# A change to a kernel

A Trainium2 kernel in raw Bass for eight cores. Each change is traced through the code before it is run; then its result is given, and at the end why.

## The inputs

From the reference program:

~~~python
kernel_name = 'mk_decoder_preln_d2_seqx_r8_5d44d4'
~~~

The reference program's inputs, by name, type and shape, before any split over the cores:

~~~text
x: float32 [128, 64, 128]
ctx_1024: float32 [128, 64, 128]
L0_attn_Wq: float32 [128, 128]
L0_attn_Wk: float32 [128, 128]
L0_attn_Wv: float32 [128, 128]
L0_attn_Wo: float32 [128, 128]
L0_xattn_igate_w: float32 [8, 384]
L0_xattn_igate_b: float32 [8]
L0_xattn_fgate_w: float32 [8, 384]
L0_xattn_fgate_b: float32 [8]
L0_xattn_ln_scale: float32 [128]
L0_ffn_gate_w: float32 [8, 128]
L0_ffn_W1: float32 [8, 192, 128]
L0_ffn_W2: float32 [8, 128, 96]
L0_ffn_Ws1: float32 [384, 128]
L0_ffn_Ws2: float32 [128, 192]
L1_attn_ln_gamma: float32 [128]
L1_attn_ln_beta: float32 [128]
L1_attn_Wq: float32 [128, 128]
L1_attn_bq: float32 [128]
L1_attn_Wk: float32 [128, 128]
L1_attn_bk: float32 [128]
L1_attn_Wv: float32 [128, 128]
L1_attn_bv: float32 [128]
L1_attn_Wo: float32 [128, 128]
L1_attn_bo: float32 [128]
L1_xattn_Wq: float32 [128, 128]
L1_xattn_bq: float32 [128]
L1_xattn_Wk: float32 [128, 128]
L1_xattn_bk: float32 [128]
L1_xattn_Wv: float32 [128, 128]
L1_xattn_bv: float32 [128]
L1_xattn_Wo: float32 [128, 128]
L1_xattn_bo: float32 [128]
L1_ffn_wg1: float32 [128, 32]
L1_ffn_bg1: float32 [32]
L1_ffn_wg2: float32 [32, 40]
L1_ffn_bg2: float32 [40]
L1_ffn_We: float32 [20, 128, 128]
L1_ffn_be: float32 [20, 128]
~~~

## The kernel

This version passes the check below. Parts that the changes do not touch are left out, as marked.

~~~python
import concourse.bass as bass
from concourse import mybir
from contextlib import ExitStack
fp32 = mybir.dt.float32
bf16 = mybir.dt.bfloat16
ALU = mybir.AluOpType
ACT = mybir.ActivationFunctionType
AX = mybir.AxisListType
CORES = 8
P = 128
SEQ = 64
BPT = P // SEQ
D = 128
LN_EPS = 1e-5
TG = 2
NB = TG * BPT
TOK = TG * P
WARM_START = 16
def only(n, count):
    return (n,) if 0 <= n < count else ()
class Stage:
    pass
class Bank:
    def __init__(self, ap):
        self.ap, self.left = ap, None
    def claim(self, pe):
        if self.left:
            pe.wait_ge(*self.left)
class Idle:
    def __init__(self, g):
        self.zeros, self.set = g.sb("idle_zeros", [P, P], bf16), g.sem("idle_set")
    def setup_pool(self, pool):
        pool.memset(self.zeros[:, :], 0.0).then_inc(self.set, 1)
    def work(self, pe, bank, count):
        if count:
            bank.claim(pe)
        for _ in range(count):
            pe.matmul(bank.ap, self.zeros[:, :], self.zeros[:, :].unsqueeze(1).to_broadcast([P, 4, P]), start=True, stop=True)
class Tables:
    EXP_LN, SILU, GELU = "natural_log_exp_and_others", "silu_and_others", "gelu_and_others"
# ... lines 41 to 46 left out
class LayerNorm:
    def __init__(self, g, name, tiles, by_pool=(), twice=False):
# ... lines 49 to 57 left out
        self.step, self.root_step = g.sem(name + "_step"), g.sem(name + "_root_step")
# ... lines 59 to 69 left out
    def roots(self, act, first):
        q = slice(first, first + TG)
        while self.rooted in self.by_pool:
            self.rooted += 1
        self.tables.use(act, Tables.EXP_LN)
        act.wait_ge(self.step, 2 * TG * (self.rooted + 1))
        act.activation(self.log[:, 0, q], self.mv[:, q, 1], ACT.Ln, bias=self.eps[:, 0:1]).then_inc(self.root_step, 1)
        if self.twice:
            act.activation(self.log[:, 1, q], self.mv[:, q, 1], ACT.Ln, bias=self.eps[:, 1:2], scale=1.0 + LN_EPS).then_inc(self.root_step, 1)
        act.wait_ge(self.root_step, self.steps_before(self.rooted) + self.roots_of)
        act.activation(self.rstd[:, :, q], self.log[:, :, q], ACT.Exp, scale=-0.5).then_inc(self.root_step, 1)
        self.rooted += 1
    def powers(self, pool, first, call):
        q = slice(first, first + TG)
        v = self.v
        step = self.steps_before(call)
# ... lines 86 to 98 left out
    def scale(self, n):
# ... lines 100 to 102 left out
def linear_attention(g):
    HD = 8
    NH = D // HD
    KVW = D + NH
    EVERY = 2
    NORM, PROJECT, ROPE, SUMS, OUT, WEIGH, FINAL, ADD = 1, 2, 3, 4, 5, 6, 7, 8
    N = g.tiles // TG
# ... lines 110 to 119 left out
    qT = g.sb("la_qT", [D, TOK])
    kvm = g.sb("la_kvm", [D, TG, BPT, KVW])
    den = g.sb("la_den", [P, TG, NH])
    at = g.sb("la_at", [P, TG, D])
# ... lines 124 to 128 left out
    xnT_ps, qT_ps, y_ps = (b.ap[:, 0:TOK] for b in (xnT_b, qT_b, y_b))
    o_ps = o_b.ap[:, 0:TG * KVW].rearrange("p (t n) -> p t n", t=TG)
    (ones_set, xn_done, xnT_ready, xnT_done, qkv_done, rope_ab, rope_sum, v_done, qk_done, kv_sum, kvm_done, qT_ready,
     qT_done, o_done, den_step, at_done, atT_ready, atT_done, y_done, x_new) = (
# ... lines 133 to 137 left out
    s.added = lambda j: EVERY * j + ADD
    def group(t, lag):
        return only((t - lag) // EVERY, N) if (t - lag) % EVERY == 0 else ()
# ... lines 141 to 217 left out
    def act(act, t):
# ... lines 219 to 242 left out
        for j in group(t, ROPE):
# ... lines 244 to 247 left out
            for h in range(BPT):
                r = slice(SEQ * h, SEQ * h + SEQ)
                act.activation(vo[r, :, h, 0:D], qkv_ps[r, :, 2 * D:3 * D], ACT.Copy).then_inc(v_done, 1)
    def pool(pool, t):
        normalise(pool, t, range(BY_DVE, N))
        for j in group(t, ROPE):
# ... lines 254 to 256 left out
            pool.tensor_tensor(av, av, bv[:, :, ::-1], ALU.add).then_inc(rope_sum, 1)
    def dve(dve, t):
        for j in group(t, ADD):
            rows = g.x[:, TG * j:TG * j + TG, :]
            dve.wait_ge(y_done, j + 1)
            dve.tensor_tensor(rows, rows, y_ps.rearrange("p (t d) -> p t d", t=TG), ALU.add).then_inc(x_new, 1)
        for j in group(t, WEIGH):
# ... lines 264 to 266 left out
            dve.tensor_scalar(den[:, :, :], o_ps[:, :, D:KVW], 1e-6, None, ALU.add).then_inc(den_step, 1)
# ... lines 268 to 270 left out
            dve.tensor_tensor(at[:, :, :].rearrange("p t (h e) -> p t h e", h=NH),
                              o_ps[:, :, 0:D].rearrange("p t (h e) -> p t h e", h=NH),
                              den[:, :, :].unsqueeze(3).to_broadcast([P, TG, NH, HD]), ALU.mult).then_inc(at_done, 1)
# ... lines 274 to 277 left out
        for j in group(t, ROPE):
# ... lines 279 to 283 left out
            for to, angles in ((ra, rope_c), (rb, rope_s)):
                dve.tensor_tensor(to[:, :, :], qkv_ps[:, :, 0:2 * D], angles[:, :].unsqueeze(1).to_broadcast([P, TG, 2 * D]),
                                  ALU.mult).then_inc(rope_ab, 1)
        for j in group(t, OUT):
            dve.wait_ge(kv_sum, j + 1)
            if j >= 1:
                dve.wait_ge(o_done, j)
            dve.tensor_tensor(kvm[:, :, :, :], kv_ps, kv_mask[:, :].unsqueeze(1).unsqueeze(1).to_broadcast([D, TG, BPT, KVW]),
                              ALU.mult).then_inc(kvm_done, 1)
# ... lines 293 to 353 stand in the diff
            for h2 in range(2):
# ... lines 355 to 394 stand in the diff
            if j >= 2:
# ... lines 396 to 439 stand in the diff
                act.wait_ge(gates_ready, j)
                act.wait_ge(kE_done, 2 * j)
# ... lines 442 to 486 stand in the diff
            if j == 0:
                pe.wait_ge(casts_done, 2)
                pe.wait_ge(g.mid, 16)
# ... lines 490 to 497 stand in the diff
            f1.claim(pe)
            for k in range(TG):
                mm = pe.transpose(qT_ps[:, P * k:P * k + P], q_tok[:, k, :], g.ident[:, :])
            mm.then_inc(qT_in_ps, 1)
            f1.left = (qT_done, j + 1)
        for j in prepared(t, "k_turn"):
            if j == 0:
                pe.wait_ge(g.ctx_in, 16 * g.CTX_LOADS)
            f1.claim(pe)
            for k in range(NB):
                mm = pe.transpose(kT_ps[:, SEQ * k:SEQ * k + SEQ], g.ctx_rows[0:SEQ, NB * j + k, :], g.ident[0:SEQ, 0:SEQ])
            mm.then_inc(kT_in_ps, 1)
            f1.left = (kT_done, j + 1)
# ... lines 511 to 517 stand in the diff
        dve.wait_ge(den_step, 3 * j + 1)
        dve.tensor_tensor(den[:, :, :], sums, den[:, :, :], ALU.max).then_inc(den_step, 1)
        dve.wait_ge(den_step, 3 * j + 2)
        dve.tensor_scalar(den[:, :, :], den[:, :, :], 1e-6, None, ALU.add).then_inc(den_step, 1)
        dve.wait_ge(den_step, 3 * j + 3)
        dve.reciprocal(den[:, :, :], den[:, :, :]).then_inc(h_done, 1)
        dve.wait_ge(h_done, 2 * j + 1)
# ... lines 525 to 540 stand in the diff
                dve.scalar_tensor_tensor(out=hn[:, k, :], in0=h[:, u, k, :], scalar=ln_h.mean(k), in1=lns[:, :],
                                         op0=ALU.subtract, op1=ALU.mult).then_inc(hn_done, 1)
            for k in range(TG):
                dve.wait_ge(hn_done, TG * j + k + 1)
                op = dve.scalar_tensor_tensor(out=g.x[:, TG * j + k, :], in0=hn[:, k, :], scalar=ln_h.scale(k),
                                              in1=g.x[:, TG * j + k, :], op0=ALU.mult, op1=ALU.add)
            op.then_inc(x_new, 1)
        for j in prepared(t, "stats"):
            dve.wait_ge(*x_ready(j))
            ln.statistics(dve, group_rows(g, j))
# ... lines 551 to 557 stand in the diff
                dve.wait_ge(qT_in_ps, j)
            for k in range(TG):
                n = TG * j + k
# ... lines 561 to 582 stand in the diff
            dve.tensor_tensor(floor[:, :], cs[:, :], cm[:, :], ALU.add).then_inc(gate_step, 1)
    s.pe, s.act, s.pool, s.dve, s.setup_pool = pe, act, pool, dve, setup_pool
    return s
def router(g, name, hidden, x_ready, warm):
    if hidden:
        ROOTS, NORM, TURN, COPY, HIDDEN, GELU, LOGITS, BEST, EXP, SECOND, WEIGHTS = 0, 1, 1, 2, 2, 3, 3, 4, 4, 5, 6
    else:
        ROOTS, NORM, TURN, COPY, LOGITS, BEST, EXP, SECOND, WEIGHTS = 1, 2, 3, 4, 5, 6, 7, 7, 8
    N, EVERY = g.tiles // TG, 4
# ... lines 592 to 594 left out
    E = 20 if hidden else 8
# ... lines 596 to 598 left out
    wgate, first = g.c[name + "_gate"], g.c[name + "_first"]
# ... lines 600 to 612 left out
    f0, f1 = g.front
# ... lines 614 to 616 left out
    xn_done, tr_ready, xT_done, h_ready, h_done, lg_ready, lg_done, top_step, ex_ready, ex_done, rw_done = (
        g.sem(f"{name}_{k}") for k in ("xn_done", "tr_ready", "xT_done", "h_ready", "h_done", "lg_ready", "lg_done",
# ... lines 619 to 623 left out
    steps = [0]
    def group(t, lag):
        return only((t - lag) // EVERY, N) if (t - lag) % EVERY == 0 else ()
# ... lines 627 to 693 left out
    def then(dve, op):
        steps[0] += 1
        op.then_inc(top_step, 1)
        dve.wait_ge(top_step, steps[0])
    def dve_first(dve, t):
        for b in block(t, WEIGHTS):
# ... lines 700 to 703 left out
            dve.tensor_tensor(rw[:, BT * b:BT * b + BT, 0:E], pick[:, 0, :, :], over_experts(den[:, :]),
                              ALU.mult).then_inc(rw_done, 1)
            dve.wait_ge(rw_done, b + 1)
    def dve(dve, t):
# ... lines 708 to 716 left out
        for b in block(t, BEST):
            dve.wait_ge(lg_ready, b + 1)
            if hidden:
                dve.tensor_tensor(lg[:, :, :], lg_ps, bg2.unsqueeze(1).to_broadcast([P, BT, E]), ALU.add).then_inc(lg_done, 1)
# ... lines 721 to 734 left out
    return s
def silu_experts(g, router, x_ready):
    N, E, UNITS = g.tiles // TG, 8, 8
    SILU, HIDDEN, WEIGHT, WEIGH, DOWN, HB = 1, 2, 3, 4, 5, 4
# ... lines 739 to 745 stand in the diff
    xT, rw9 = g.xT["r0"], g.rw["r0"]
    sel = g.sb("se_sel16", [PARTS_END, UNITS, P], bf16)
    rw = g.sb("se_rw", [PARTS_END, 2, TOK], bf16)
    rest = g.sb("se_rest", [E + 1, TOK])
# ... lines 750 to 753 left out
    up_b, b_b, out_b = g.main[0:UP], g.main[3:5], g.main[5]
    f0 = g.front[0]
    rw_ps = f0.ap[0:E + 1, 0:TOK]
    turn_b = lambda k: f0 if k < N - 1 else out_b
    out_ps = out_b.ap[:, 0:TOK]
    (cleared, casts_done, rwT_ready, rw_part, up_ready, b_ready, silu_done, hid_done, hw_done, part_done, yT_done,
     y_ready, x_new) = (g.sem("se_" + k) for k in (
# ... lines 761 to 770 left out
    def group(t, lag):
        return only((t - lag) // UNITS, N) if (t - lag) % UNITS == 0 else ()
    def act(act, t):
        for k in range(3):
            if t == CASTS[k]:
# ... lines 776 to 778 left out
                act.activation(sel[PARTS[k], :, :], sel32, ACT.Copy).then_inc(casts_done, 1)
        for k in group(t, OUT):
# ... lines 781 to 783 left out
            act.activation(yT[:, :], out_ps, ACT.Copy).then_inc(yT_done, 1)
# ... lines 785 to 797 left out
    def pe(pe, t):
        for n in only(t, ALL):
            k, unit = n // UNITS, n % UNITS
            bank = up_b[n % UP]
# ... lines 802 to 820 left out
        for n in only(t - WEIGHT, ALL):
            k, unit = n // UNITS, n % UNITS
            bank = b_b[n % 2]
# ... lines 824 to 871 left out
def softmax_attentions(g, x_ready):
    G, M, HD = 4, 4, 8
    H, W = G * M, M * SEQ
    HB, VW = H // 2, HD + 1
    OWN = g.tiles // TG
# ... lines 877 to 880 left out
    MAX, EXP, TURN, VALUES = 1, 2, 3, 5
    WEIGH, FINAL, ADD = 9, 10, 11
    SCALE = 1.0 / HD ** 0.5
    s = Stage()
    causal = lambda j: j < OWN
# ... lines 886 to 889 left out
    s.added = lambda j: starts[OWN + j] + ADD
    W_ = {n: {k: g.c[f"{n}_{k}"] for k in ("wqk", "wv", "wo", "bo", "cols")} for n in ("sa", "xa")}
# ... lines 892 to 896 left out
    cm = g.sb("at_cm16", [P, SEQ], bf16)
# ... lines 898 to 904 left out
    VBS = 3
    vB = g.sb("at_vB", [P, VBS, NB, HB, 2 * VW])
# ... lines 907 to 910 left out
    at = g.sb("at_at", [P, TG, D])
    atT = g.sb("at_atT", [D, TOK])
    s_b, pT_b, at_b = g.main[0:4], g.main[4], g.main[5]
    f0, f1 = g.front
# ... lines 915 to 928 left out
    before = lambda j: x_ready(j) if causal(j) else (x_new, j - OWN + 1)
    by_row = lambda m: m.rearrange("p (b s) -> p b s", b=NB)
# ... lines 931 to 933 left out
    def group(t, lag):
        return (starts.index(t - lag),) if t - lag in starts else ()
# ... lines 936 to 941 left out
    def setup_pool(pool):
# ... lines 943 to 945 left out
        for half in range(2):
            ones = vB[SEQ * half:SEQ * half + SEQ, :, :, :, VW * half + HD:VW * half + VW]
# ... lines 948 to 984 left out
    def act(act, t):
# ... lines 986 to 992 left out
        for j in other(t, -3):
            act.wait_ge(qk_ready, j + 1)
            act.wait_ge(s_ready, 2 * PPG * (j - 1))
            for k in range(2):
                act.activation(ra[:, j % 2, k, :], f1.ap[:, TOK * k:TOK * k + TOK], ACT.Identity,
                               bias=W_["xa"]["cols"][:, k:k + 1]).then_inc(qk_out, 1)
# ... lines 999 to 1029 left out
    def pe(pe, t):
# ... lines 1031 to 1080 left out
        for j in own(t, -1) + other(t, -4):
            bank = f1 if causal(j) else f0
# ... lines 1083 to 1131 left out
    def rotate(dve, j, part):
        bank, dst, ready, done = ((f1, ra[:, j % 2], qk_ready, qk_out), (f0, rb, qk2_ready, rb_done))[part]
# ... lines 1134 to 1203 left out
def linear_experts(g, router, out_tokens):
    E, C = 20, 4
    CH = E // C
    BY_ACT, BY_DVE = (1, 3), (0, 2, 4)
    N = g.tiles
    EARLY = 3
    PAIR, BIAS, FOLD, ADD = 3, 5, 5, 6
    HURRIED, LAST = N - 2, N - 1
# ... lines 1212 to 1222 left out
    def tile(t, lag=0):
        return only((t - lag) // 2, N) if (t - lag) % 2 == 0 else ()
    def group(t, lag):
        return only((t - lag) // (2 * TG), N // TG) if (t - lag) % (2 * TG) == 0 else ()
# ... lines 1227 to 1248 left out
    def pe(pe, t):
        for n, c in products(t):
            bank = e_b(n, c)
# ... lines 1252 to 1293 left out
    def dve(dve, t):
        for n in tile(t, PAIR):
            p = prod[:, n % 2, :, :]
            if n == HURRIED:
                dve.wait_ge(act_prod, n * 2 + 2)
                dve.wait_ge(dve_prod, n * 3 + 3)
                dve.tensor_tensor(p[:, 4, :], p[:, 3, :], p[:, 4, :], ALU.add).then_inc(pair_done, 1)
            if n == LAST:
                dve.wait_ge(dve_prod, n * 3 + 3)
                dve.tensor_tensor(p[:, 4, :], p[:, 2, :], p[:, 4, :], ALU.add).then_inc(pair_done, 1)
        for n, c in products(t - 1):
            if c in BY_DVE:
# ... lines 1306 to 1310 left out
                dve.tensor_tensor(prod[:, n % 2, c, :].rearrange("p (e d) -> p e d", e=C),
                                  e_b(n, c).ap.rearrange("p (e d) -> p e d", e=C),
                                  rw[:, n, C * c:C * c + C].unsqueeze(2).to_broadcast([P, C, D]), ALU.mult).then_inc(dve_prod, 1)
        for n in tile(t, FOLD):
            q, sum_ = part[:, n % 2, :], acc[:, n % 2, :]
            if n == LAST:
# ... lines 1317 to 1319 left out
                dve.tensor_tensor(p[:, 4, :], p[:, 3, :], p[:, 4, :], ALU.add).then_inc(pair_done, 1)
                dve.wait_ge(pair_done, 3)
            dve.wait_ge(acc_done, n * 4 + 4)
            if n == LAST:
                dve.tensor_tensor(sum_, sum_, p[:, 4, :], ALU.add).then_inc(pair_done, 1)
                dve.wait_ge(pair_done, 4)
            dve.tensor_tensor(q, sum_[:, 0:2 * D], sum_[:, 2 * D:4 * D], ALU.add).then_inc(fold_done, 1)
            dve.wait_ge(fold_done, n * 2 + 1)
            dve.tensor_tensor(q[:, 0:D], q[:, 0:D], q[:, D:2 * D], ALU.add).then_inc(fold_done, 1)
        for n in tile(t, ADD):
# ... lines 1330 to 1332 left out
            dve.tensor_tensor(q[:, 0:D], b_b.ap[:, 0:D], q[:, 0:D], ALU.add).then_inc(part_done, 1)
            dve.wait_ge(part_done, n + 1)
            dve.tensor_tensor(g.x[:, n, :], g.x[:, n, :], q[:, 0:D], ALU.add).then_inc(x_new, 1)
    s.pe, s.act, s.dve, s.pool, s.sync = pe, act, dve, pool, sync
    return s
# ... lines 1338 to 1345 stand in the diff
}
def unpacked(g, tile, keys, shapes):
    at = 0
    for key in keys:
        shape = shapes[key]
# ... lines 1351 to 1360 left out
def decoder_kernel(nc, w, shapes, x_tokens, ctx_tokens, ctx_rows, out_tokens, tiles):
    g = Stage()
    with ExitStack() as held:
        g.tiles = tiles
        g.sb = lambda name, shape, dt=fp32: held.enter_context(nc.sbuf_tensor(name, shape, dt))
        g.sem = lambda name: held.enter_context(nc.semaphore(name))
# ... lines 1367 to 1370 left out
        g.rw = {"r0": g.sb("r0_rw", [P, tiles, 9])}
        g.xT = {"r0": g.sb("r0_xT", [D, tiles * P])}
        g.ident16 = g.sb("ident16", [P, P], bf16)
        g.c = {}
        packs = {n: g.sb("pack_" + n, list(w[n].shape)) for n in PACKS}
        for n, keys in PACKS.items():
            unpacked(g, packs[n], keys, shapes)
        g.ident = g.c["ident"]
        psum = held.enter_context(nc.psum_tensor("psum", [P, 8, 512], fp32))
        banks = [Bank(psum[:, k, :]) for k in range(8)]
        g.main_all, g.main, g.front = psum, banks[0:6], banks[6:8]
        g.x_in = [g.sem(f"x_in{j}") for j in range(tiles // TG)]
        g.first, g.early, g.mid, g.late, g.last = (g.sem(n + "_in") for n in PACKS)
# ... lines 1384 to 1390 stand in the diff
        g.idle = Idle(g)
        g.ln_eps, g.eps_set = g.sb("ln_eps", [P, 2]), g.sem("eps_set")
        r0 = router(g, "r0", False, lambda j: ml.x_ready(j), warm=(0, 0, 4, 4))
        se = silu_experts(g, r0, lambda j: ml.x_ready(j))
        at = softmax_attentions(g, se.x_ready)
# ... lines 1396 to 1403 stand in the diff
        g.rw["r1"] = g.sb("r1_rw", [P, tiles, 20])
        g.xT["r1"] = g.sb("r1_xT", [D, tiles * P])
        r1 = router(g, "r1", True, at.x_ready, warm=(0, 2, 2, 9))
        le = linear_experts(g, r1, out_tokens)
# ... lines 1408 to 1415 stand in the diff
        order = [la, ml, r0, se, at, r1, le]
        late_order = [la, ml, r0, se, at, le, r1]
        ticks = range(-1, start[le] + 2 * tiles + 6)
        with nc.Block() as blk:
            @blk.sync
            def _(sp):
                for j in range(tiles // TG):
# ... lines 1423 to 1430 stand in the diff
                le.sync(sp)
            @blk.scalar
            def _(act):
                act.dma_start(packs["first"][:, :], w["first"]).then_inc(g.first, 16)
# ... lines 1435 to 1442 left out
            def _(pe):
                pe.wait_ge(g.idle.set, 1)
                g.idle.work(pe, g.front[1], WARM_START)
                pe.wait_ge(g.first, 16)
# ... lines 1447 to 1461 left out
            def _(dve):
                dve.wait_ge(g.first, 16)
                dve.tensor_copy(g.ident16[:, :], g.ident).then_inc(ident16_done, 1)
# ... lines 1465 to 1471 left out
def shape_constants():
# ... lines 1473 to 1478 left out
    c = {}
    c["ident"] = np.eye(128, dtype=np.float32)
    c["rope_c"] = np.tile(np.repeat(cos, 2, axis=1), (2, 32))
    s = np.stack([sin, -sin], axis=-1).reshape(64, 8)
    c["rope_s"] = np.tile(s, (2, 32))
# ... lines 1484 to 1502 stand in the diff
    owner = np.where(unit < 768, unit // 96, 8)
    c["se_sel"] = (owner[None, :] == np.arange(9)[:, None]).reshape(9, 8, 128)
    c["at_rope"] = np.stack([np.tile(np.repeat(cos.T, 2, axis=0), (16, 1)),
                             np.tile(np.stack([-sin.T, sin.T], axis=1).reshape(8, 64), (16, 1))], axis=1)
    c["at_causal"] = np.tile(np.where(s <= t, 0.0, -1e30), (2, 1))
    return {k: np.ascontiguousarray(v, dtype=np.float32) for k, v in c.items()}
def laid_out(inputs):
    import numpy as np
    i = inputs
    c = {}
# ... lines 1513 to 1526 stand in the diff
    for k in range(2):
        up[k, 0:768] = w1[:, 96 * k:96 * k + 96].reshape(768, 128)
        up[k, 768:960] = ws1[192 * k:192 * k + 192]
    c["se_w1"] = up.transpose(2, 0, 1).reshape(128, 2, 8, 128)
# ... lines 1531 to 1536 left out
    masks = [feature // 8 % 4 == np.arange(4)[None]]
# ... lines 1538 to 1555 left out
def packed(arrays, keys):
    import numpy as np
    flat = [arrays[k].reshape(arrays[k].shape[0], -1) for k in keys]
    return np.concatenate([np.pad(a, ((0, 128 - a.shape[0]), (0, 0))) for a in flat], axis=1)
def kernel(**inputs):
# ... lines 1561 to 1564 left out
    inputs = {k: _np.asarray(v) for k, v in inputs.items()}
    nc = _bacc.Bacc("TRN2", target_bir_lowering=False, num_devices=1)
    batch = inputs["x"].shape[0] // CORES
    arrays = {**shape_constants(), **laid_out(inputs)}
# ... lines 1569 to 1575 stand in the diff
    aps = {k: nc.dram_tensor(f"in_{k}", v.shape, _mybir.dt.from_np(v.dtype), kind="ExternalInput").ap()
           for k, v in per_core[0].items()}
    out = nc.dram_tensor("out", per_core[0]["x"].shape, _mybir.dt.float32, kind="ExternalOutput").ap()
    decoder_kernel(nc, aps, shapes, aps["x"], aps["ctx"], aps["ctx_rows"], out, batch * SEQ // P)
# ... lines 1580 to 1582 left out
~~~

## The check

Each version is built for the chip and then run in the instruction-level simulator with its race detector on. The run must end, and the outputs must be finite and agree with the reference within bounds. A version can fail by a data race, a semaphore race, a deadlock, NaN or inf, wrong values, a read of memory that it has not written, or a refusal by the build. The simulator fills memory that was never written with NaN and refuses most reads of bytes that still belong to an earlier tile.

## Change 1, to the kernel above

~~~diff
--- before.py
+++ after.py
@@ -293,61 +293,70 @@
     s.pe, s.act, s.pool, s.dve, s.setup_pool = pe, act, pool, dve, setup_pool
     return s
 def mlstm(g, x_ready):
-    N, ROWS = g.tiles // TG, g.tiles * BPT
+    N = g.tiles // TG
     NH, HD = 8, 16
     HP = NH // 2
     VW = HD + 1
-    BANKS = 4
-    IDLE = 2
-    STEPS = dict(stats=9, roots=8, k_turn=8, norm=7, k_copy=7, q_turn=6, q_copy=5, gates=4, masks=4, logs=3, scans=2, args=1,
+    GW = 32
+    STEPS = dict(stats=9, roots=8, k_turn=8, norm=7, k_copy=7, q_turn=6, q_copy=5, gates=4, masks=5, logs=3, scans=2, args=1,
                  floor_turn=1, floor_exp=0, values=0)
     FIRST_STEPS = {**STEPS, **dict(stats=6, roots=6, k_turn=7, norm=5, k_copy=6, q_turn=5, q_copy=4)}
     SECOND_STEPS = {**STEPS, **dict(stats=8)}
-    EXP, WEIGH, VALUES = 1, 2, 3
-    LAST = NB + VALUES
+    EVERY = 4
+    EXP, WEIGH, VALUES, LAST = 1, 1, 2, 4
     s = Stage()
-    wg, gate_b, lns, m_h2, m_pair, keep, restart, m_par, m_hp = (g.c["ml_" + k] for k in (
-        "wg", "gate_b", "scale", "m_h2", "m_pair", "keep", "restart", "m_par", "m_hp"))
+    wg, gate_b, lns, m_h2, m_par, m_hp, ones_h2, ones_hp = (g.c["ml_" + k] for k in (
+        "wg", "gate_b", "scale", "m_h2", "m_par", "m_hp", "ones_h2", "ones_hp"))
     causal32 = g.c["ml_causal"]
-    wgc = g.sb("ml_wgc", [D, 40])
+    wgc = g.sb("ml_wgc", [D, 2, GW])
     causal = g.sb("ml_causal16", [P, SEQ], bf16)
     q_tok = g.sb("ml_q_tok", [P, TG, D])
-    qT = g.sb("ml_qT", [D, TOK])
+    qT = g.sb("ml_qT", [D, 2, TOK])
     kT = g.sb("ml_kT", [D, TOK])
-    qG = g.sb("ml_qG", [D, 2, HP, TOK])
     kE = g.sb("ml_kE", [D, 2, NB, 2, SEQ])
     vB = g.sb("ml_vB", [P, 2, NB, HP, 2, VW])
-    argL, argR = g.argL, g.argR
+    argL, argR = g.sb("ml_argL", [P, 2, 2, SEQ]), g.sb("ml_argR", [P, 2, HP, SEQ])
     fl = g.sb("ml_fl", [P, 2, TG, NH])
     h = g.sb("ml_h", [P, 2, TG, D])
-    f_abs, f_min, cs, gg, cm, floor = (g.sb("ml_" + k, [NH, TOK]) for k in ("f_abs", "f_min", "cs", "gg", "cm", "floor"))
-    dE = g.sb("ml_dE", [P, BANKS, HP, SEQ])
-    cT = g.sb("ml_cT", [P, BANKS, HP, SEQ])
+    ones, zeros = g.sb("ml_ones", [P, SEQ]), g.sb("ml_zeros", [P, SEQ])
+    f_abs, f_min, cs, gg, cm, floor = (g.sb("ml_" + k, [P, SEQ]) for k in ("f_abs", "f_min", "cs", "gg", "cm", "floor"))
+    dE = g.sb("ml_dE", [P, NB, HP, SEQ])
+    cT = g.sb("ml_cT", [P, HP, NB, SEQ])
     den = g.sb("ml_den", [P, TG, NH])
     hn = g.sb("ml_hn", [P, TG, D])
     ln, ln_h = LayerNorm(g, "ml_ln", g.tiles), LayerNorm(g, "ml_lnh", TG, by_pool=[N - 1])
-    row_b, out_b = g.main[0:BANKS], g.main[4:6]
+    row_b, out_b = g.main[0:NB], g.main[4:6]
     f0, f1 = g.front
-    s_ps = [b.ap[:, 0:HP * SEQ].rearrange("p (h s) -> p h s", h=HP) for b in row_b]
-    e_ps = [b.ap[:, HP * SEQ:2 * HP * SEQ].rearrange("p (h s) -> p h s", h=HP) for b in row_b]
+    s_ps = [b.ap[:, 0:TOK] for b in row_b]
+    e_ps = [b.ap[:, TOK:TOK + HP * SEQ].rearrange("p (h s) -> p h s", h=HP) for b in row_b]
+    s_all = g.main_all[:, 0:HP, 0:TOK].rearrange("p h (b t) -> p h b t", b=NB)
+    e_all = g.main_all[:, 0:NB, TOK:TOK + HP * SEQ]
     out_ps = [b.ap[:, 0:NH * VW] for b in out_b]
-    kT_ps, gate_ps, qT_ps = f1.ap[:, 0:TOK], f0.ap[:, 0:TOK], f1.ap[:, 0:TOK]
+    kT_ps, qT_ps = f1.ap[:, 0:TOK], f1.ap[:, 0:TOK]
+    f_ps, i_ps = f0.ap[:, 0:SEQ], f0.ap[:, SEQ:2 * SEQ]
     fl_ps = f0.ap[:, 0:TG * NH].rearrange("p (t h) -> p t h", t=TG)
-    (vB_set, casts_done, q_done, qT_in_ps, kT_in_ps, qT_done, qG_done, kT_done, kE_done, vB_done, gates_ready, f_step,
+    (consts_set, vB_set, casts_done, q_done, qT_in_ps, kT_in_ps, qT_done, kT_done, kE_done, vB_done, gates_ready, f_step,
      gate_step, argL_done, argR_done, scores_ready, exps_done, c_done, fl_ready, fl_done, pv_done, den_step, h_done, hn_done, x_new) = (
         g.sem("ml_" + k) for k in (
-            "vB_set", "casts_done", "q_done", "qT_in_ps", "kT_in_ps", "qT_done", "qG_done", "kT_done", "kE_done", "vB_done",
+            "consts_set", "vB_set", "casts_done", "q_done", "qT_in_ps", "kT_in_ps", "qT_done", "kT_done", "kE_done", "vB_done",
             "gates_ready", "f_step", "gate_step", "argL_done", "argR_done", "scores_ready", "exps_done", "c_done", "fl_ready", "fl_done",
             "pv_done", "den_step", "h_done", "hn_done", "x_new"))
     VB_SET = 1 + 4
     s.x_ready = lambda j: (x_new, j + 1)
     s.prep = FIRST_STEPS["stats"]
+    s.added = lambda j: EVERY * j + LAST + 2
     by_row = lambda m: m.rearrange("p (b t) -> p b t", b=NB)
     def prepared(t, step):
         steps = lambda j: FIRST_STEPS if j == 0 else SECOND_STEPS if j == 1 else STEPS
-        return [j for j in range(N) if t == NB * j - steps(j)[step]]
+        return [j for j in range(N) if t == EVERY * j - steps(j)[step]]
+    def group(t, lag):
+        return only((t - lag) // EVERY, N) if (t - lag) % EVERY == 0 else ()
+    def tile(t, lag):
+        return [(j, k) for k in range(TG) for j in group(t, lag + k)]
     def setup_pool(pool):
         ln_h.setup_pool(pool)
+        pool.memset(ones[:, :], 1.0).then_inc(consts_set, 1)
+        pool.memset(zeros[:, :], 0.0).then_inc(consts_set, 1)
         pool.memset(vB[:, :, :, :, :, :], 0.0).then_inc(vB_set, 1)
         pool.wait_ge(vB_set, 1)
         for u in range(2):
@@ -355,40 +364,40 @@
                 pool.memset(vB[SEQ * h2:SEQ * h2 + SEQ, u, :, :, h2, HD:VW], 1.0).then_inc(vB_set, 1)
         pool.wait_ge(vB_set, VB_SET)
     def pool(pool, t):
-        if t == LAST + 1 + NB * (N - 1):
+        if t == EVERY * (N - 1) + LAST + 1:
             ln_h.powers(pool, 0, N - 1)
+        for j in prepared(t, "args"):
+            if j >= 2:
+                pool.wait_ge(scores_ready, j - 1)
+            pool.wait_ge(gate_step, j * 6 + 4)
+            pool.tensor_tensor(argL[:, j % 2, :, :], gg[:, :].unsqueeze(1).to_broadcast([P, 2, SEQ]),
+                               m_par[:, :].unsqueeze(2).to_broadcast([P, 2, SEQ]), ALU.mult).then_inc(argL_done, 1)
+            pool.wait_ge(gate_step, j * 6 + 5)
+            pool.tensor_tensor(argR[:, j % 2, :, :], cm[:, :].unsqueeze(1).to_broadcast([P, HP, SEQ]),
+                               m_hp[:, :].unsqueeze(2).to_broadcast([P, HP, SEQ]), ALU.mult).then_inc(argR_done, 1)
+            pool.wait_ge(argR_done, j + 1)
+        for j in prepared(t, "masks"):
+            pool.wait_ge(kT_done, j + 1)
+            if j == 0:
+                pool.wait_ge(g.mid, 16)
+            if j >= 2:
+                pool.wait_ge(scores_ready, j - 1)
+            for h2 in range(2):
+                pool.tensor_tensor(kE[:, j % 2, :, h2, :], by_row(kT[:, :]), m_h2[:, h2:h2 + 1].unsqueeze(2).to_broadcast([D, NB, SEQ]),
+                                   ALU.mult).then_inc(kE_done, 1)
+            pool.wait_ge(kE_done, 2 * j + 2)
         for j in prepared(t, "values"):
             if j == 0:
                 pool.wait_ge(vB_set, VB_SET)
                 pool.wait_ge(g.ctx_in, 16 * g.CTX_LOADS)
             if j >= 2:
-                pool.wait_ge(pv_done, NB * (j - 1))
+                pool.wait_ge(pv_done, TG * (j - 1))
             for h2 in range(2):
                 r = slice(SEQ * h2, SEQ * h2 + SEQ)
                 pool.tensor_copy(vB[r, j % 2, :, :, h2, 0:HD],
                                  g.ctx_rows[r, NB * j:NB * j + NB, :].rearrange("p b (hp two e) -> p b hp two e", two=2, e=HD)
                                  [:, :, :, h2, :]).then_inc(vB_done, 1)
                 pool.wait_ge(vB_done, 2 * j + h2 + 1)
-        for j in prepared(t, "args"):
-            pool.wait_ge(gate_step, j * 6 + 5)
-            pool.wait_ge(qG_done, HP * (j + 1))
-            if j == 0:
-                pool.wait_ge(g.args_in, 16 * g.ARG_LOADS)
-            if j >= 2:
-                pool.wait_ge(scores_ready, NB * (j - 1))
-            for hp in range(HP):
-                pool.tensor_tensor(argR[32:40, j % 2, :, hp, :], by_row(cm[:, :]),
-                                   m_hp[0:8, hp:hp + 1].unsqueeze(2).to_broadcast([8, NB, SEQ]), ALU.mult).then_inc(argR_done, 1)
-            pool.wait_ge(argR_done, HP * (j + 1))
-        for j in prepared(t, "masks"):
-            pool.wait_ge(qT_done, j + 1)
-            if j == 0:
-                pool.wait_ge(g.mid, 16)
-            if j >= 2:
-                pool.wait_ge(scores_ready, NB * (j - 1))
-            for hp in range(HP):
-                pool.tensor_tensor(qG[:, j % 2, hp, :], qT[:, :], m_pair[:, hp:hp + 1].to_broadcast([D, TOK]),
-                                   ALU.mult).then_inc(qG_done, 1)
     def act(act, t):
         for j in prepared(t, "floor_exp"):
             act.wait_ge(fl_ready, j + 1)
@@ -396,44 +405,29 @@
                 act.wait_ge(h_done, 2 * (j - 1))
             g.tables.use(act, Tables.EXP_LN)
             act.activation(fl[:, j % 2, :, :], fl_ps, ACT.Exp, scale=-1.0).then_inc(fl_done, 1)
-        for r in only(t - EXP, ROWS):
+        for j in group(t, EXP):
             g.tables.use(act, Tables.EXP_LN)
-            act.wait_ge(scores_ready, r + 1)
-            if r >= BANKS:
-                act.wait_ge(c_done, r - BANKS + 1)
-            act.activation(dE[:, r % BANKS, :, :], e_ps[r % BANKS], ACT.Exp).then_inc(exps_done, 1)
-        for j in prepared(t, "args"):
+            act.wait_ge(scores_ready, j + 1)
+            if j >= 1:
+                act.wait_ge(c_done, j)
+            act.activation(dE[:, :, :, :].rearrange("p b h s -> p b (h s)"), e_all, ACT.Exp).then_inc(exps_done, 1)
+        for j in prepared(t, "logs"):
             if j == 0:
-                act.wait_ge(g.args_in, 16 * g.ARG_LOADS)
-            act.wait_ge(gate_step, j * 6 + 5)
-            if j >= 2:
-                act.wait_ge(scores_ready, NB * (j - 1))
-            for h2 in range(2):
-                act.activation(argL[0:8, j % 2, :, h2, :], by_row(gg[:, :]), ACT.Copy,
-                               scale=m_par[0:8, h2:h2 + 1]).then_inc(argL_done, 1)
-        for j in prepared(t, "logs"):
+                act.wait_ge(g.mid, 16)
             act.wait_ge(gates_ready, j + 1)
             if j >= 1:
                 act.wait_ge(gate_step, j * 6 - 4)
             g.tables.use(act, Tables.EXP_LN)
-            act.activation(f_abs[:, :], gate_ps[32:40, :], ACT.Abs, bias=gate_b[32:40, 1:2]).then_inc(f_step, 1)
+            act.activation(f_abs[:, :], f_ps, ACT.Abs, bias=gate_b[:, 1:2]).then_inc(f_step, 1)
             act.wait_ge(f_step, j * 3 + 1)
             act.activation(f_abs[:, :], f_abs[:, :], ACT.Exp, scale=-1.0).then_inc(f_step, 1)
             act.wait_ge(f_step, j * 3 + 2)
             act.activation(f_abs[:, :], f_abs[:, :], ACT.Ln, bias=1.0).then_inc(f_step, 1)
-        for j in prepared(t, "masks"):
-            if j == 0:
-                act.wait_ge(g.mid, 16)
-            act.wait_ge(kT_done, j + 1)
-            if j >= 2:
-                act.wait_ge(scores_ready, NB * (j - 1))
-            for h2 in range(2):
-                act.activation(kE[:, j % 2, :, h2, :], by_row(kT[:, :]), ACT.Copy, scale=m_h2[:, h2:h2 + 1]).then_inc(kE_done, 1)
         for j in prepared(t, "q_copy"):
             act.wait_ge(qT_in_ps, j + 1)
-            if j >= 1:
-                act.wait_ge(qG_done, j * HP)
-            act.activation(qT[:, :], qT_ps, ACT.Copy).then_inc(qT_done, 1)
+            if j >= 2:
+                act.wait_ge(scores_ready, j - 1)
+            act.activation(qT[:, j % 2, :], qT_ps, ACT.Copy).then_inc(qT_done, 1)
         for j in prepared(t, "k_copy"):
             act.wait_ge(kT_in_ps, j + 1)
             if j >= 1:
@@ -442,45 +436,61 @@
             act.activation(kT[:, :], kT_ps, ACT.Copy).then_inc(kT_done, 1)
         for j in prepared(t, "roots"):
             ln.roots(act, TG * j)
-        for j in only((t - LAST - 1) // NB, N - 1) if (t - LAST - 1) % NB == 0 else ():
-            ln_h.roots(act, 0)
+        for j in group(t, LAST + 1):
+            if j < N - 1:
+                ln_h.roots(act, 0)
     def pe(pe, t):
-        for r in only(t, ROWS):
-            j, u, b, bank = r // NB, r // NB % 2, r % NB, row_b[r % BANKS]
-            if r == 0:
-                g.idle.work(pe, bank, 8)
-            if b == 0:
-                pe.wait_ge(qG_done, HP * j + HP)
-                pe.wait_ge(kE_done, 2 * j + 2)
-                pe.wait_ge(argL_done, 2 * j + 2)
-                pe.wait_ge(argR_done, HP * j + HP)
-            g.idle.work(pe, bank, IDLE)
-            pe.matmul(s_ps[r % BANKS], kE[:, u, b, :, :], qG[:, u, :, SEQ * b:SEQ * b + SEQ], start=True, stop=True)
-            pe.matmul(e_ps[r % BANKS], argL[:, u, b, :, :], argR[:, u, b, :, :], start=True, stop=False)
-            pe.matmul(e_ps[r % BANKS], g.ident16[:, :], causal[:, :].unsqueeze(1).to_broadcast([P, HP, SEQ]),
-                      start=False, stop=True).then_inc(scores_ready, 1)
-            bank.left = (c_done, r + 1)
-        for r in only(t - VALUES, ROWS):
-            j, u, b, n = r // NB, r // NB % 2, r % NB, r // BPT
-            q = slice(SEQ * (r % BPT), SEQ * (r % BPT) + SEQ)
-            if r % BPT == 0:
-                g.idle.work(pe, out_b[n % 2], 3 if r >= ROWS - BPT else 0)
-            pe.wait_ge(c_done, r + 1)
-            if b == 0:
+        for j in group(t, 0):
+            u = j % 2
+            g.idle.work(pe, row_b[0], 8 if j == 0 else 3)
+            pe.wait_ge(kE_done, 2 * j + 2)
+            pe.wait_ge(qT_done, j + 1)
+            for b in range(NB):
+                row_b[b].claim(pe)
+            for b in range(NB):
+                for hp in range(HP):
+                    f = slice(2 * HD * hp, 2 * HD * hp + 2 * HD)
+                    pe.matmul(s_ps[hp][:, SEQ * b:SEQ * b + SEQ], kE[f, u, b, :, :], qT[f, u, SEQ * b:SEQ * b + SEQ],
+                              start=True, stop=True, tile_position=(2 * HD * hp, 0), skip_group_check=True)
+            for b in range(NB):
+                pe.matmul(e_ps[b], g.ident16[:, :], causal[:, :].unsqueeze(1).to_broadcast([P, HP, SEQ]),
+                          start=True, stop=False, skip_group_check=True)
+            pe.wait_ge(argL_done, j + 1)
+            for b in range(NB):
+                r = slice(GW * b, GW * b + GW)
+                pe.matmul(e_ps[b], argL[r, u, :, :], ones_hp[r, :, :], start=False, stop=False,
+                          tile_position=(GW * b, 0), skip_group_check=True)
+            pe.wait_ge(argR_done, j + 1)
+            for b in range(NB):
+                r = slice(GW * b, GW * b + GW)
+                mm = pe.matmul(e_ps[b], ones_h2[r, :, :], argR[r, u, :, :], start=False, stop=True,
+                               tile_position=(GW * b, 0), skip_group_check=True)
+            mm.then_inc(scores_ready, 1)
+            for b in range(NB):
+                row_b[b].left = (c_done, j + 1)
+        for j, k in tile(t, VALUES):
+            u = j % 2
+            g.idle.work(pe, out_b[k], 3)
+            pe.wait_ge(c_done, j + 1)
+            if k == 0:
                 pe.wait_ge(vB_done, 2 * j + 2)
-            if r % BPT == 0:
-                out_b[n % 2].claim(pe)
+            out_b[k].claim(pe)
             for hp in range(HP):
-                mm = pe.matmul(out_ps[n % 2][q, 2 * VW * hp:2 * VW * hp + 2 * VW], cT[:, r % BANKS, hp, :],
-                               vB[:, u, b, hp, :, :], start=True, stop=True)
+                for i in range(BPT):
+                    b = BPT * k + i
+                    mm = pe.matmul(out_ps[k][SEQ * i:SEQ * i + SEQ, 2 * VW * hp:2 * VW * hp + 2 * VW], cT[:, hp, b, :],
+                                   vB[:, u, b, hp, :, :], start=True, stop=True, tile_position=(0, SEQ * i))
             mm.then_inc(pv_done, 1)
-            out_b[n % 2].left = (h_done, 2 * j + 2)
+            out_b[k].left = (h_done, 2 * j + 2)
         for j in prepared(t, "floor_turn"):
             g.idle.work(pe, f0, 6 if j == 0 else 0)
             pe.wait_ge(gate_step, j * 6 + 6)
             f0.claim(pe)
             for k in range(TG):
-                mm = pe.transpose(fl_ps[:, k, :], floor[:, P * k:P * k + P], g.ident[0:NH, 0:NH])
+                for i in range(BPT):
+                    b = BPT * k + i
+                    mm = pe.matmul(fl_ps[SEQ * i:SEQ * i + SEQ, k, :], floor[:, :], g.ident[:, GW * b:GW * b + NH],
+                                   start=True, stop=True, tile_position=(0, SEQ * i))
             mm.then_inc(fl_ready, 1)
             f0.left = (fl_done, j + 1)
         for j in prepared(t, "gates"):
@@ -490,8 +500,14 @@
             pe.wait_ge(qT_done, j + 1)
             pe.wait_ge(kT_done, j + 1)
             f0.claim(pe)
-            pe.matmul(gate_ps[0:40, :], wg[:, 0, :], qT[:, :], start=True, stop=False)
-            pe.matmul(gate_ps[0:40, :], wgc[:, :], kT[:, :], start=False, stop=True).then_inc(gates_ready, 1)
+            for gate, to in ((1, f_ps), (0, i_ps)):
+                for b in range(NB):
+                    pe.matmul(to[GW * b:GW * b + GW, :], wg[:, 0, gate, :], qT[:, j % 2, SEQ * b:SEQ * b + SEQ], start=True, stop=False,
+                              tile_position=(0, GW * b), skip_group_check=True)
+                for b in range(NB):
+                    mm = pe.matmul(to[GW * b:GW * b + GW, :], wgc[:, gate, :], kT[:, SEQ * b:SEQ * b + SEQ], start=False, stop=True,
+                                   tile_position=(0, GW * b), skip_group_check=True)
+            mm.then_inc(gates_ready, 1)
             f0.left = (gate_step, j * 6 + 4)
         for j in prepared(t, "q_turn"):
             pe.wait_ge(q_done, TG * j + TG)
@@ -511,7 +527,7 @@
     def normalise(dve, j):
         o = g.main_all[:, 4:6, 0:NH * VW].rearrange("p t (h v) -> p t h v", v=VW)
         sums = o[:, :, :, HD]
-        dve.wait_ge(pv_done, NB * j + NB)
+        dve.wait_ge(pv_done, TG * j + TG)
         dve.wait_ge(fl_done, j + 1)
         dve.scalar_tensor_tensor(out=den[:, :, :], in0=sums, scalar=-1.0, in1=fl[:, j % 2, :, :],
                                  op0=ALU.mult, op1=ALU.max).then_inc(den_step, 1)
@@ -525,16 +541,16 @@
         dve.tensor_tensor(h[:, j % 2, :, :].rearrange("p t (h e) -> p t h e", h=NH), o[:, :, :, 0:HD],
                           den[:, :, :].unsqueeze(3).to_broadcast([P, TG, NH, HD]), ALU.mult).then_inc(h_done, 1)
     def dve(dve, t):
-        for r in only(t - WEIGH, ROWS):
-            dve.wait_ge(exps_done, r + 1)
-            if r >= BANKS:
-                dve.wait_ge(pv_done, r - BANKS + 1)
-            dve.tensor_tensor(cT[:, r % BANKS, :, :], s_ps[r % BANKS], dE[:, r % BANKS, :, :], ALU.mult).then_inc(c_done, 1)
-        for j in only((t - LAST) // NB, N) if (t - LAST) % NB == 0 else ():
+        for j in group(t, WEIGH):
+            dve.wait_ge(exps_done, j + 1)
+            if j >= 1:
+                dve.wait_ge(pv_done, TG * j)
+            dve.tensor_tensor(cT[:, :, :, :], s_all, dE[:, :, :, :].rearrange("p b h s -> p h b s"), ALU.mult).then_inc(c_done, 1)
+        for j in group(t, LAST):
             normalise(dve, j)
             dve.wait_ge(h_done, 2 * j + 2)
             ln_h.statistics(dve, [(k, h[:, j % 2, k, :]) for k in range(TG)])
-        for j in only((t - LAST - 2) // NB, N) if (t - LAST - 2) % NB == 0 else ():
+        for j in group(t, LAST + 2):
             u = j % 2
             ln_h.wait_roots(dve, j)
             for k in range(TG):
@@ -551,7 +567,7 @@
             if j == 0:
                 dve.wait_ge(g.mid, 16)
                 dve.tensor_copy(causal[:, :], causal32[:, :]).then_inc(casts_done, 1)
-                dve.tensor_tensor(wgc[:, :], wg[:, 1, :], wg[:, 2, :], ALU.add).then_inc(casts_done, 1)
+                dve.tensor_tensor(wgc[:, :, :], wg[:, 1, :, :], wg[:, 2, :, :], ALU.add).then_inc(casts_done, 1)
         for j in prepared(t, "norm"):
             ln.wait_roots(dve, j)
             if j >= 1:
@@ -561,22 +577,24 @@
                 dve.tensor_scalar(q_tok[:, k, :], g.x[:, n, :], ln.mean(n), ln.scale(n),
                                   ALU.subtract, ALU.mult).then_inc(q_done, 1)
         for j in prepared(t, "scans"):
+            if j == 0:
+                dve.wait_ge(consts_set, 2)
             dve.wait_ge(f_step, j * 3 + 1)
-            dve.tensor_scalar(f_min[:, :], gate_ps[32:40, :], gate_b[32:40, 1:2], 0.0,
-                              ALU.add, ALU.min).then_inc(gate_step, 1)
+            dve.tensor_scalar(f_min[:, :], f_ps, gate_b[:, 1:2], 0.0, ALU.add, ALU.min).then_inc(gate_step, 1)
             dve.wait_ge(f_step, j * 3 + 3)
             dve.wait_ge(gate_step, j * 6 + 1)
             dve.tensor_tensor(f_min[:, :], f_min[:, :], f_abs[:, :], ALU.subtract).then_inc(gate_step, 1)
             dve.wait_ge(gate_step, j * 6 + 2)
-            dve.tensor_tensor_scan(cs[:, :], keep[0:NH, 0:TOK], f_min[:, :], 0.0, ALU.mult, ALU.add).then_inc(gate_step, 1)
-            if j >= 1:
-                dve.wait_ge(argL_done, j * 2)
-                dve.wait_ge(argR_done, HP * j)
+            dve.tensor_tensor_scan(cs[:, :], ones[:, :], f_min[:, :], 0.0, ALU.mult, ALU.add).then_inc(gate_step, 1)
+            if j >= 1:
+                dve.wait_ge(argL_done, j)
             dve.wait_ge(gate_step, j * 6 + 3)
-            dve.scalar_tensor_tensor(out=gg[:, :], in0=gate_ps[0:8, :], scalar=gate_b[0:8, 0:1], in1=cs[:, :],
+            dve.scalar_tensor_tensor(out=gg[:, :], in0=i_ps, scalar=gate_b[:, 0:1], in1=cs[:, :],
                                      op0=ALU.add, op1=ALU.subtract).then_inc(gate_step, 1)
+            if j >= 1:
+                dve.wait_ge(argR_done, j)
             dve.wait_ge(gate_step, j * 6 + 4)
-            dve.tensor_tensor_scan(cm[:, :], restart[0:NH, 0:TOK], gg[:, :], -1e30, ALU.add, ALU.max).then_inc(gate_step, 1)
+            dve.tensor_tensor_scan(cm[:, :], zeros[:, :], gg[:, :], -1e30, ALU.add, ALU.max).then_inc(gate_step, 1)
             if j >= 1:
                 dve.wait_ge(fl_ready, j)
             dve.wait_ge(gate_step, j * 6 + 5)
@@ -739,7 +757,7 @@
     OUT = UNITS + DOWN
     PARTS = [slice(32 * k, 32 * k + E + 1) for k in range(3)]
     PARTS_END = PARTS[2].stop
-    CASTS = (-24, -22, -20)
+    CASTS = (-21, -19, -17)
     UP = 3
     s = Stage()
     w1, w2, sel32 = g.c["se_w1"], g.c["se_w2"], g.c["se_sel"]
@@ -1338,8 +1356,8 @@
 PACKS = {
     "first": ("ident", "la_wqkv"),
     "early": ("rope_c", "rope_s", "kv_mask", "la_wo"),
-    "mid": ("ml_wg", "ml_gate_b", "ml_scale", "ml_m_h2", "ml_m_pair", "ml_keep", "ml_restart", "ml_m_par", "ml_m_hp",
-            "ml_causal", "r0_gate", "r0_first"),
+    "mid": ("ml_wg", "ml_gate_b", "ml_scale", "ml_m_h2", "ml_m_par", "ml_m_hp", "ml_ones_h2", "ml_ones_hp", "ml_causal",
+            "r0_gate", "r0_first"),
     "late": ("se_w1", "se_w2", "se_sel", "at_rope", "at_causal") + tuple(
         f"{n}_{k}" for n in ("sa", "xa") for k in ("wqk", "wv", "wo", "bo", "cols")),
     "last": ("r1_gate", "r1_first", "r1_wg1", "r1_bg1", "r1_bg2", "le_we", "le_be"),
@@ -1384,7 +1402,6 @@
         g.EARLY = 1
         g.ctx_in, g.CTX_LOADS = g.sem("ctx_in"), 1
         g.tokens_in = g.sem("tokens_in")
-        g.args_in, g.ARG_LOADS = g.sem("args_in"), 2
         g.stored = g.sem("stored")
         ident16_done = g.sem("ident16_done")
         g.tables = Tables()
@@ -1396,8 +1413,6 @@
         whole = g.sb
         with ExitStack() as shared:
             g.sb = lambda name, shape, dt=fp32: shared.enter_context(nc.sbuf_tensor(name, shape, dt))
-            g.argL = g.sb("ml_argL", [40, 2, NB, 2, SEQ])
-            g.argR = g.sb("ml_argR", [40, 2, NB, 4, SEQ])
             la = linear_attention(g)
             ml = mlstm(g, la.x_ready)
         g.sb = whole
@@ -1408,8 +1423,8 @@
         start, at_tick = {}, 0
         start[la] = 0
         start[ml] = start[la] + la.added(0) + ml.prep
-        start[r0] = start[ml] + 9
-        start[se] = start[ml] + 18
+        start[r0] = start[ml] + ml.added(0)
+        start[se] = start[r0] + 9
         start[at] = start[se] + 34
         start[r1] = start[at] + at.added(0)
         start[le] = start[at] + at.ticks
@@ -1423,8 +1438,6 @@
                     sp.dma_start(g.x[:, TG * j:TG * j + TG, :], x_tokens[:, TG * j:TG * j + TG, :]).then_inc(g.x_in[j], 16)
                 sp.dma_start(packs["mid"][:, :], w["mid"]).then_inc(g.mid, 16)
                 sp.dma_start(g.ctx_rows[:, :, :], ctx_rows).then_inc(g.ctx_in, 16)
-                sp.dma_start(g.argL[:, :, :, :, :], w["argL"]).then_inc(g.args_in, 16)
-                sp.dma_start(g.argR[:, :, :, :, :], w["argR"]).then_inc(g.args_in, 16)
                 sp.dma_start(packs["late"][:, :], w["late"]).then_inc(g.late, 16)
                 sp.dma_start(g.ctx_tokens[:, :, :], ctx_tokens).then_inc(g.tokens_in, 16)
                 sp.dma_start(packs["last"][:, :], w["last"]).then_inc(g.last, 16)
@@ -1484,19 +1497,15 @@
     head = np.arange(128) // 8
     same = (head[:, None] == head[None, :]).astype(np.float32)
     c["kv_mask"] = np.concatenate([same, (head[:, None] == np.arange(16)[None]).astype(np.float32)], axis=1)
-    p, h8 = np.arange(128), np.arange(8)
-    c["ml_m_h2"] = (p[:, None] // 16 % 2 == np.arange(2)[None])
-    c["ml_m_pair"] = (p[:, None] // 32 == np.arange(4)[None]) / 16 ** 0.5
-    first = np.arange(TOK) % 64 == 0
-    c["ml_keep"] = np.tile(1.0 - first, (8, 1))
-    c["ml_restart"] = np.tile(-1e30 * first, (8, 1))
-    c["ml_m_par"] = (h8[:, None] % 2 == np.arange(2)[None])
-    c["ml_m_hp"] = -1.0 * (h8[:, None] // 2 == np.arange(4)[None])
+    p = np.arange(128)
+    c["ml_m_h2"] = (p[:, None] // 16 % 2 == np.arange(2)[None]) / 16 ** 0.5
+    head = np.where(p % 32 < 8, p % 32, -9)
+    own_half, own_pair = head[:, None] % 2 == np.arange(2)[None], head[:, None] // 2 == np.arange(4)[None]
+    c["ml_m_par"], c["ml_m_hp"] = own_half & (head >= 0)[:, None], -1.0 * own_pair
+    c["ml_ones_h2"] = np.repeat(c["ml_m_par"][:, :, None], 64, axis=2)
+    c["ml_ones_hp"] = np.repeat(own_pair[:, :, None], 64, axis=2)
     t, s = np.arange(64)[:, None], np.arange(64)[None]
     c["ml_causal"] = np.tile(np.where(t <= s, 0.0, -1e30), (2, 1))
-    c["argL"], c["argR"] = np.zeros((40, 2, NB, 2, 64)), np.zeros((40, 2, NB, 4, 64))
-    c["argL"][32:40] = (h8[:, None] % 2 == np.arange(2)[None])[:, None, None, :, None]
-    c["argR"][0:8] = (h8[:, None] // 2 == np.arange(4)[None])[:, None, None, :, None]
     for name, tiles, experts in (("r0_first", TG, 8), ("r1_first", TG, 20)):
         c[name] = np.broadcast_to(np.arange(experts) > 0, (128, tiles, experts))
     unit = np.arange(1024)
@@ -1513,14 +1522,13 @@
     c["la_wqkv"] = np.concatenate([i["L0_attn_Wq"], i["L0_attn_Wk"], i["L0_attn_Wv"]], axis=1)
     c["la_wo"] = i["L0_attn_Wo"]
     f32 = np.float32
-    wg = np.zeros((128, 3, 40), f32)
-    wg[:, :, 0:8] = i["L0_xattn_igate_w"].reshape(8, 3, 128).transpose(2, 1, 0)
-    wg[:, :, 32:40] = i["L0_xattn_fgate_w"].reshape(8, 3, 128).transpose(2, 1, 0)
+    wg = np.zeros((128, 3, 2, 32), f32)
+    gb = np.zeros((4, 32, 2), f32)
+    for k, name in enumerate(("igate", "fgate")):
+        wg[:, :, k, 0:8] = i[f"L0_xattn_{name}_w"].reshape(8, 3, 128).transpose(2, 1, 0)
+        gb[:, 0:8, k] = i[f"L0_xattn_{name}_b"]
     c["ml_wg"] = wg
-    gb = np.zeros((40, 2), f32)
-    gb[0:8, 0] = i["L0_xattn_igate_b"]
-    gb[32:40, 1] = i["L0_xattn_fgate_b"]
-    c["ml_gate_b"] = gb
+    c["ml_gate_b"] = gb.reshape(128, 2)
     c["ml_scale"] = np.tile(i["L0_xattn_ln_scale"], (128, 1))
     w1, ws1 = i["L0_ffn_W1"], i["L0_ffn_Ws1"]
     up = np.zeros((2, 1024, 128), f32)
@@ -1569,7 +1577,7 @@
     shapes = {k: v.shape for k, v in arrays.items()}
     by_partition = lambda m: _np.ascontiguousarray(m.reshape(-1, P, m.shape[-1]).transpose(1, 0, 2))
     rows_twice = lambda m: _np.ascontiguousarray(_np.tile(m.transpose(1, 0, 2), (BPT, 1, 1)))
-    shared = {"argL": arrays["argL"], "argR": arrays["argR"], **{n: packed(arrays, keys) for n, keys in PACKS.items()}}
+    shared = {n: packed(arrays, keys) for n, keys in PACKS.items()}
     own = lambda m, c: m[batch * c:batch * (c + 1)]
     per_core = [{"x": by_partition(own(inputs["x"], c)), "ctx": by_partition(own(inputs["ctx_1024"], c)),
                  "ctx_rows": rows_twice(own(inputs["ctx_1024"], c)), **shared} for c in range(CORES)]
~~~

### Trace

1. Hunks in order.
- mlstm head: `GW`, `EVERY = 4`, `LAST = 4`. `qG`, `keep`, `restart` and `m_pair` go. `qT` gains two slots; `argL`/`argR` become [P,...]; gate tensors become [P, 64]; `ones`/`zeros` are new. `s_ps` is now indexed by head pair, `e_ps` by row; `s_all`, `e_all`, `f_ps`, `i_ps` and `consts_set` are new.
- Pool: two more memsets; args and masks rewritten.
- ACT: one Exp per group; the kE and argL work leaves; q_copy and logs waits change.
- PE: row-tiled scores, column-tiled gates and floor turn, values two rows per bank.
- DVE: one weighing per group, scans per partition.
- Elsewhere: `CASTS`, packs, removed arg DMAs, start ticks, host constants.

2. Do the score products name the right data? For hp, `f` is partitions 32hp..32hp+31, heads 2hp and 2hp+1. `kE[f, u, b, :, :]` is [32, 2, 64], giving 128 output partitions (h2, s); `qT[f, u, 64b..]` is [32, 64]. The output is bank hp, columns 64b..64b+63, so `s_all` as p h b t matches `cT[P, HP, NB, SEQ]`. `dE` is written from `e_all` as b, (h s) and read as `p h b s`. All three operands are [128,4,4,64], three free dims like the existing `kvm` operation. The factor 1/4 moved from `m_pair` to `m_h2`, and the gates still read unmasked `kT`. This agrees.

3. Do row tiles collide in PSUM? The TensorE page warns that different row tiles must not write one bank together. Scores: row tile 32hp writes bank hp only. The argL and argR matmuls use `tile_position=(GW * b, 0)` with `e_ps[b]`, bank b only. Thus row tile k always meets bank k. The ident16 and idle matmuls use all rows, so they share each row group with a neighbouring tile and are not a second tile of the same mode. Start partitions 0/32/64/96 are legal positions in the Trainium skill's TensorE page. No collision appears.

4. Are partial sums lost by `start=True`? In bank b the scores (columns 0..255) are finished single matmuls. The causal matmul then clears bits over the bank, not data, and sets those of 256..511; both later matmuls have start=False and add. For the gates, `start=True` on quadrant b clears only that quadrant. The f group closes for all b before the i group starts, so clearing its bits harms nothing. Each quadrant opens once per gate and adds once.

5. Exponent algebra. `argL = gg*m_par` times `ones_hp` selects parity and pair; `ones_h2` times `argR = -cm` selects the same head. Rows with p%32 >= 8: head is -9, -9 % 2 is 1, but `& (head >= 0)` clears it, and -9//2 = -5 matches no pair. Is their data NaN? `wg` columns 8..31 are zero and M is 32, so PSUM is written with 0; f_abs becomes ln 2, and cs, gg, cm stay finite. Zero times finite is zero.

6. Scans. `ones`/`zeros` are set by Pool, and DVE waits `consts_set` 2 at j=0. Each partition holds one (row, head), so each scan starts afresh. j=0: Abs after gates_ready 1, f_step 1, then DVE reads `f_ps`; this keeps ACT and DVE out of bank f0 together. gate_step runs 1..6; f0.left is gate_step 4, the last PSUM read. j=1: the gg write waits argL_done 1 and the cm write waits argR_done 1, while Pool emits one of each per group. The floor write waits fl_ready j. Closed.

7. Buffer reuse. j=2: masks and args wait scores_ready 1, meaning group 0 is complete since matmuls complete in order. `qT` slot 0 at j=2 waits scores_ready 1; gates(0) stand before scores(0) on PE. `kT` waits gates_ready j and kE_done 2j; Pool makes two per group. `dE` waits c_done j; `cT` waits pv_done 2j; `vB` waits 2(j-1), with two pv_done per group. Banks 0..3 are all claimed and then left on c_done j+1. DVE reaches c_done only after exps_done, so both readers are finished.

8. Floor turn: `floor[:, :]` [128,64] against `ident[:, 32b:32b+8]` gives [64,8] at partitions 64i, i.e. out[t,h] = floor[32b+h,t]. Values: 34 columns at 34hp, partitions 64i, bank 4+k. Column tiles occupy disjoint partitions. Normalise waits pv_done 2j+2, covering both banks.

9. Deadlock by ticks relative to ml. Group j: k_copy 4j-7, masks 4j-5, gates 4j-4, logs 4j-3, scans 4j-2, args 4j-1, scores 4j, Exp and weigh 4j+1, values 4j+2 and 4j+3, normalise 4j+4, roots 4j+5, x 4j+6. gates(j+1) on PE at 4j claims fl_done j+1; ACT runs floor_exp at 4j first, needing only fl_ready from 4j-1. No cycle. j=0 follows its earlier preparation, k_copy -6 and masks -5. The last group's roots go to Pool at tick 4(N-1)+5 after its statistics.

10. Does moving the router break the front banks? r0 begins at ml+6; its statistics can meet x_new in the same tick, with ml placed earlier in `late_order`. TURN falls at residue 1 mod 4: ml's last debt on f1 is then to q_copy (ACT, an earlier tick, ml first); f0 would be owed by scans at residue 2, which up to their gate_step 4 need only ACT and Pool work not behind r0. LOGITS at residue 3 could be owed fl_done, produced by ACT at residue 0 from a turn already issued. Which bank r0 uses is left out; neither choice gives a cycle. se keeps r0+9 and its casts keep their absolute ticks (15-21 = 18-24 = -6).

11. Pack waits: PE waits `g.mid` in gates(0) before reading `ones_hp`; ACT waits it in logs(0) before `gate_b`; Pool in masks(0), before args; DVE in the cast step. ident16's wait in the PE block is left out, but that use is unchanged. Removed names `g.argL`, `h8`, `first`, `ROWS` have no printed use left. SBUF shrinks: `qG`, the old args and two scan masks exceed the additions. r1 and le buffers may overlay ml's, but come after x_new; their setup lines are left out.

12. Weighing: no fault found. The riskiest access is the tiled accumulation into banks 0..3 by several row groups; `tile_position=(GW * b, 0)` paired with `e_ps[b]`, and the claims on c_done, close it. Remaining doubt lies in the router lines left out and in builder rules for fp32 row tiles at 96. The forecast is that it passes.

Verdict before the run: it passes the check (chance of passing: 83 in 100).

### Result

The version passed the check. It also gave the right result on a Trainium2 chip.

## Why change 1 passed

A near version failed with a data race:

~~~text
PsumBankConflict: PSUM bank conflict (core 0): PE WRITE(psum) and the earlier PE WRITE(psum) both use PSUM bank 1, partitions 0-31, and nothing orders them: the earlier instruction is PE instruction #158 and engine PE is only synchronized with PE instructions through #132. PSUM collision: two Tensor Engine matmuls from different row tiles (stationary operands at SBUF partitions 32 and 0, tiling mode 32x128) write the same PSUM bank quadrant (partitions 0-127 and 0-127) without ordering. The PE array runs different row tiles of one tiling mode concurrently; on trn2 this is NRT error 1004 (PSUM_COLLISION) at 4 or more fp32 columns per matmul and silently wrong sums at 1-2 columns.
[cut]
~~~

From that version to this one (the hunks that bear on the fault; 5 others are left out):

~~~diff
--- before.py
+++ after.py
@@ -328,8 +328,8 @@
     row_b, out_b = g.main[0:NB], g.main[4:6]
     f0, f1 = g.front
-    s_ps = [b.ap[:, 0:HP * SEQ].rearrange("p (h s) -> p h s", h=HP) for b in row_b]
-    e_ps = [b.ap[:, HP * SEQ:2 * HP * SEQ].rearrange("p (h s) -> p h s", h=HP) for b in row_b]
-    s_tile = [g.main_all[:, BPT * k:BPT * k + BPT, 0:HP * SEQ] for k in range(TG)]
-    e_tile = [g.main_all[:, BPT * k:BPT * k + BPT, HP * SEQ:2 * HP * SEQ] for k in range(TG)]
+    s_ps = [b.ap[:, 0:TOK] for b in row_b]
+    e_ps = [b.ap[:, TOK:TOK + HP * SEQ].rearrange("p (h s) -> p h s", h=HP) for b in row_b]
+    s_all = g.main_all[:, 0:HP, 0:TOK].rearrange("p h (b t) -> p h b t", b=NB)
+    e_all = g.main_all[:, 0:NB, TOK:TOK + HP * SEQ]
     out_ps = [b.ap[:, 0:NH * VW] for b in out_b]
     kT_ps, qT_ps = f1.ap[:, 0:TOK], f1.ap[:, 0:TOK]
@@ -448,8 +448,8 @@
             for b in range(NB):
                 row_b[b].claim(pe)
-            for step in range(NB):
+            for b in range(NB):
                 for hp in range(HP):
-                    b, f = (hp + step) % NB, slice(2 * HD * hp, 2 * HD * hp + 2 * HD)
-                    pe.matmul(s_ps[b][:, hp, :], kE[f, u, b, :, :], qT[f, u, SEQ * b:SEQ * b + SEQ],
+                    f = slice(2 * HD * hp, 2 * HD * hp + 2 * HD)
+                    pe.matmul(s_ps[hp][:, SEQ * b:SEQ * b + SEQ], kE[f, u, b, :, :], qT[f, u, SEQ * b:SEQ * b + SEQ],
                               start=True, stop=True, tile_position=(2 * HD * hp, 0), skip_group_check=True)
             for b in range(NB):
~~~

The rule, from the message and from the Trainium skill's page "PSUM — Partial Sum Buffer", is that two row tiles of one tiling mode must not write one PSUM bank quadrant unordered.

The near version wrote `s_ps[b]` with `b, f = (hp + step) % NB, ...`. At step 0, hp 1 (stationary operand at partition 32) writes bank 1. At step 1, hp 0 (partition 0) writes bank 1 too, with no wait between them. The message names bank 1 and operands at 32 and 0, so this is very likely the pair, though it prints no line. Rotating the banks only spaced such writes within one PE stream.

This version writes `s_ps[hp][:, SEQ * b:SEQ * b + SEQ]`, so row tile 32hp reaches only bank hp. The later products use `tile_position=(GW * b, 0)` with `e_ps[b]`, so row tile 32b reaches only bank b. Each bank therefore meets one 32-row tile: bank 1 sees operands at 32 in both phases. The causal product between them uses all 128 rows.

The new layout puts all four rows of a head pair in one bank. `s_all`, the `p h b s` view of `dE` and `cT[:, hp, b, :]` follow it, and one `c_done` per group releases all four banks. The simulator run passed, and the chip gave the right result.

The trace in hindsight. The forecast was right. Step 3 decided it: "row tile k always meets bank k" holds for scores, argL and argR. It names the wrong page for the warning, which stands in the PSUM page; the TensorE page only gives one PSUM bank per row tile in its recipe for combined row and column tiling.

Step 9 is false where it says of floor_exp "needing only fl_ready": the code also has `act.wait_ge(h_done, 2 * (j - 1))`. For j = 2 that is h_done 2, given by normalise(0) at tick 4, before floor_exp(2) at tick 8, so no cycle follows.

Step 10 rested on router lines left out, for its banks and its statistics; step 11 on ident16's unseen wait and on the unprinted setup of r1 and le. The pass settles the final doubt about fp32 row tiles at 96, and the chip result agrees.

To carry over. When a matmul is split into row tiles by `tile_position`, list the (row tile, PSUM bank) pairs over every loop trip and phase. Rotating banks between steps does not order two row tiles that write the same bank quadrant.
